# A change to a kernel

A Trainium2 kernel in raw Bass. Each change is traced through the code before it is run; then its result is given, and at the end why.

## The inputs

The reference program's inputs, by name, type and shape:

~~~text
x: float32 [625, 512]
src: int32 [20000]
dst: int32 [20000]
edge_weight: float32 [20000]
node_vec: float32 [625]
L0_gnn_W0_1: float32 [512, 512]
L0_gnn_W1_1: float32 [512, 512]
L0_gnn_b1: float32 [512]
L0_gnn_W0_2: float32 [512, 512]
L0_gnn_W1_2: float32 [512, 512]
L0_gnn_b2: float32 [512]
L0_mix_Wq: float32 [512, 512]
L0_mix_bq: float32 [512]
L0_mix_Wk: float32 [512, 512]
L0_mix_bk: float32 [512]
L0_mix_Wv: float32 [512, 512]
L0_mix_bv: float32 [512]
L0_mix_Wo: float32 [512, 512]
L0_mix_bo: float32 [512]
L0_mix_temperature: float32 [1]
L0_ffn_w_gate: float32 [1408, 512]
L0_ffn_w_up: float32 [1408, 512]
L0_ffn_w_down: float32 [512, 1408]
L1_gnn_W: float32 [1024, 512]
L1_gnn_b: float32 [512]
L1_mix_Wq: float32 [512, 512]
L1_mix_Wkv: float32 [1024, 512]
L1_ffn_Wg: float32 [512, 8]
L1_ffn_W1: float32 [8, 512, 1024]
L1_ffn_b1: float32 [8, 1024]
L1_ffn_W2: float32 [8, 1024, 512]
L1_ffn_b2: float32 [8, 512]
L2_gnn_W1: float32 [512, 1024]
L2_gnn_att_src1: float32 [4, 256]
L2_gnn_att_dst1: float32 [4, 256]
L2_gnn_b1: float32 [1024]
L2_gnn_W2: float32 [1024, 1024]
L2_gnn_att_src2: float32 [4, 256]
L2_gnn_att_dst2: float32 [4, 256]
L2_gnn_b2: float32 [1024]
L2_gnn_fcW: float32 [1024, 512]
L2_gnn_fcb: float32 [512]
L2_mix_Wq: float32 [512, 512]
L2_mix_Wk: float32 [512, 512]
L2_mix_Wv: float32 [512, 512]
L2_mix_Wo: float32 [512, 512]
L2_mix_omega_q: float32 [64, 64]
L2_mix_omega_k: float32 [64, 64]
L2_ffn_Wr: float32 [15, 512]
L2_ffn_br: float32 [15]
L2_ffn_W1: float32 [16, 512, 2048]
L2_ffn_b1: float32 [16, 2048]
L2_ffn_W2: float32 [16, 2048, 512]
L2_ffn_b2: float32 [16, 512]
L3_gnn_weight: float32 [512, 512]
L3_mix_Wq: float32 [512, 512]
L3_mix_bq: float32 [512]
L3_mix_Wk: float32 [512, 512]
L3_mix_bk: float32 [512]
L3_mix_Wv: float32 [512, 512]
L3_mix_bv: float32 [512]
L3_mix_Wo: float32 [512, 512]
L3_mix_bo: float32 [512]
L3_mix_W1: float32 [512, 128]
L3_mix_b1: float32 [128]
L3_mix_W2: float32 [128, 512]
L3_mix_b2: float32 [512]
L3_mix_g1: float32 [512]
L3_mix_be1: float32 [512]
L3_mix_g2: float32 [512]
L3_mix_be2: float32 [512]
L3_ffn_w_up: float32 [128, 512]
L3_ffn_w_down: float32 [512, 128]
~~~

## The kernel

This version passes the check below. Parts that the changes do not touch are left out, as marked.

~~~python
from contextlib import ExitStack
import numpy as np
import concourse.bass as bass
from concourse import mybir
ALU = mybir.AluOpType
ACT = mybir.ActivationFunctionType
AX = mybir.AxisListType
F32 = mybir.dt.float32
F16 = mybir.dt.float16
BF16 = mybir.dt.bfloat16
I32 = mybir.dt.int32
U32 = mybir.dt.uint32
NODES = 625
ROWS = 125
# ... lines 15 to 42 left out
        self.sem, self.count = sem, 0
# ... lines 44 to 46 left out
    def span(self, raises):
        self.count += raises
        return self.count - raises
class Core:
    def __init__(self, nc, ctx):
# ... lines 52 to 57 stand in the diff
        self.scalar_freed = signal("scalar_freed_bank")
        self.vector_done = signal("vector_done")
        self.scalar_done = signal("scalar_done")
        self.pool_done = signal("pool_done")
        self.landed = signal("loads_landed")
# ... lines 63 to 86 left out
class Scope:
    made = 0
    def __init__(self, nc, ctx, tag):
        Scope.made += 1
        self.nc, self.ctx, self.tag = nc, ctx, f"{tag}{Scope.made}_"
    def __call__(self, name, shape, dt=F32):
        return self.ctx.enter_context(self.nc.sbuf_tensor(self.tag + name, shape, dt))
def signals(nc, ctx, tag):
# ... lines 95 to 106 left out
        for sem in held:
            nc.release_semaphore(sem)
    ctx.callback(clear)
    return signal
class Turns:
# ... lines 112 to 117 left out
        assert self.names[self.met] == name, (self.names[self.met], name)
        self.met += 1
        return self.met - 1
    def bank(self, n):
# ... lines 122 to 127 stand in the diff
        self.stats = sb("stats", [ROWS, TILES, 6])
        self.mv = sb("mv", [ROWS, TILES, 2])
        self.ve = sb("ve", [ROWS, TILES])
        self.root = sb("root", [ROWS, TILES])
        self.y = sb("y", [ROWS, TILES])
        self.q = sb("q", [ROWS, TILES])
        self.unused, self.ones = sb("unused", [ROWS, 1]), ones
        self.moments_taken, self.roots_taken = signal("moments_taken"), signal("roots_taken")
        self.rows_normed = signal("rows_normed")
    def on_vector(self, dve):
        nc, done, y, q = self.core.nc, self.core.vector_done, self.y[:, :], self.q[:, :]
        def step(last):
            last.then_inc(done.sem, 1)
            dve.wait_ge(done.sem, done.up())
        for t in range(TILES):
            last = nc.vector.bn_stats(self.stats[:, t, :], self.src[:, t, :])
# ... lines 144 to 165 stand in the diff
        if like is None:
            self.stats = sb("stats", [ROWS, TILES, 6])
            self.mv = sb("mv", [ROWS, TILES, 2])
            self.ve, self.root, self.y, self.q = [sb(k, [ROWS, TILES]) for k in ("ve", "root", "y", "q")]
            self.unused = sb("unused", [ROWS, 1])
        else:
            self.stats, self.mv, self.unused = like.stats, like.mv, like.unused
            self.ve, self.root, self.y, self.q = like.ve, like.root, like.y, like.q
        self.moments_taken, self.roots_taken = signal("moments_taken"), signal("roots_taken")
# ... lines 175 to 177 left out
    def on_vector(self, dve, g, last):
        nc, done, (a, b) = self.core.nc, self.core.vector_done, self.groups[g]
        y, q, ve = self.y[:, a:b], self.q[:, a:b], self.ve[:, a:b]
        def step(last):
            last.then_inc(done.sem, 1)
            dve.wait_ge(done.sem, done.up())
# ... lines 184 to 206 stand in the diff
        if before is None:
            self.stats = sb("stats", [ROWS, TILES, 6])
            self.mv = sb("mv", [ROWS, TILES, 2])
            self.ve, self.root, self.y, self.q, self.shift = [sb(k, [ROWS, TILES]) for k in ("ve", "root", "y", "q", "shift")]
            self.unused = sb("unused", [ROWS, 1])
            self.moments_taken, self.roots_taken = signal("moments_taken"), signal("roots_taken")
            self.group_scaled, self.rows_normed = signal("group_scaled"), signal("rows_normed")
            self.groups_before = 0
        else:
            self.stats, self.mv, self.unused = before.stats, before.mv, before.unused
            self.ve, self.root, self.y, self.q, self.shift = before.ve, before.root, before.y, before.q, before.shift
            self.moments_taken, self.roots_taken = before.moments_taken, before.roots_taken
# ... lines 219 to 222 left out
    def on_vector(self, dve, g, last):
        nc, done, (a, b) = self.core.nc, self.core.vector_done, self.groups[g]
        y, q, ve, shift = [v[:, a:b] for v in (self.y, self.q, self.ve, self.shift)]
        def step(last):
            last.then_inc(done.sem, 1)
            dve.wait_ge(done.sem, done.up())
# ... lines 229 to 242 stand in the diff
        self.core.nc.scalar.activation(self.unused[:, :], ones, ACT.Sqrt)
# ... lines 244 to 250 stand in the diff
        for t in range(max(a, first), b):
            self.core.nc.scalar.activation(self.dst[:, t, :], self.src[:, t, :], ACT.Identity, bias=self.shift[:, t:t + 1],
                                           scale=self.y[:, t:t + 1]).then_inc(self.rows_normed, 1)
def w_view(w):
    return w.rearrange("(c p) n -> p c n", p=128)
def bcast(v, parts=ROWS):
    return v.rearrange("(a n) -> a n", a=1).to_broadcast([parts, v.shape[0]])
def layer0(core, c, d):
# ... lines 259 to 261 left out
    LN_EPS = 1e-5
# ... lines 263 to 267 left out
    with ExitStack() as ctx:
        sb = Scope(nc, ctx, "a0_")
# ... lines 270 to 279 left out
        signal = signals(nc, ctx, "a0_")
        sem = {n: signal(n) for n in [
            "constants_made", "x_landed0", "x_landed1", "src_landed", "dst_landed", "rows_landed", "weight_landed", "node_landed",
            "targets_made", "wq_landed", "wk_landed", "wv_landed", "w11_landed", "w01_landed", "w12_landed", "wo_landed", "w02_landed",
            "moments_taken", "roots_taken", "normed", "selector_made", "iotas_cast", "least_taken", "spread_filled",
# ... lines 285 to 294 left out
        with ExitStack() as early:
# ... lines 296 to 300 left out
            warm = sb1("warm", [ROWS, 1])
# ... lines 302 to 321 left out
            mv = sb1("mv", [ROWS, TILES, 2])
            ve = sb1("ve", [ROWS, TILES])
            root = sb1("root", [ROWS, TILES])
# ... lines 325 to 347 left out
                                                    max_val=EDGE_QUADS))
            def quad_at(n, shift):
                return nc.s_assert_within(n + shift, 0, EDGE_QUADS - 1,
                                          skip_runtime_bounds_check_because="the quads of a window end within EDGE_QUADS")
# ... lines 352 to 357 stand in the diff
                    nc.gpsimd.memset(c.ident[:, :], 0.0).then_inc(core.pool_done.sem, 1)
                    gp.wait_ge(core.pool_done.sem, core.pool_done.up())
                    nc.gpsimd.affine_select(out=c.ident[:, :], in_=c.ident[:, :], compare_op=ALU.not_equal, fill=1.0,
                                            base=0, pattern=[[-1, 128]], channel_multiplier=1)
# ... lines 362 to 467 left out
                def _(act):
# ... lines 469 to 492 left out
                    nc.scalar.activation(warm[:, :], c.ones[0:ROWS, 0:1], ACT.Sqrt)
                    nc.scalar.activation(node[:, :], node_i[:, :], ACT.Copy)
                    nc.scalar.activation(first32[:, :], node_i[:, 0:WIN], ACT.Copy)
                    nc.scalar.activation(start[:, 0:1], start_i[:, :], ACT.Copy)
                    nc.scalar.activation(order[:, 0, :], node_i[0:WINDOWS, 0:EDGE_QUADS], ACT.Copy, bias=float(EDGE_QUADS + 1),
# ... lines 498 to 504 stand in the diff
                    nc.scalar.activation(col[:, 1, :], cols_i[:, 1, :], ACT.Copy)
                    act.wait_ge(sem["rows_landed"], 16)
                    nc.scalar.activation(quad[:, :], quad_i[:, :], ACT.Copy).then_inc(sem["iotas_cast"], 1)
                    for t in range(TILES):
# ... lines 509 to 515 left out
                    for k in range(WINDOWS):
# ... lines 517 to 521 left out
                        if k >= 2:
                            act.wait_ge(sem["turned"], k - 1)
                        nc.scalar.activation(S[:, k % 2, :], sums[k % 2][:, 0:NODES], ACT.Copy).then_inc(sem["copied"], 1)
                        if k:
                            store_window(k - 1)
# ... lines 527 to 532 stand in the diff
                    done = core.vector_done
                    def step(last):
                        last.then_inc(done.sem, 1)
                        dve.wait_ge(done.sem, done.up())
                    for i, (t0, t1) in enumerate(X_PARTS):
                        dve.wait_ge(sem[f"x_landed{i}"], 16 * len(ROW_PARTS))
                        for t in range(t0, t1):
                            last = nc.vector.bn_stats(stats[:, t, :], c.x[:, t, :])
# ... lines 541 to 555 stand in the diff
                    dve.wait_ge(sem["iotas_cast"], 1)
                    nc.vector.tensor_reduce(least[:, 0:1], quad[:, :], AX.X, ALU.min)
                    nc.vector.tensor_reduce(least[:, 1:2], quad[:, :], AX.X, ALU.max).then_inc(sem["least_taken"], 1)
                    dve.wait_ge(sem["spread_filled"], 1)
                    nc.vector.tensor_scalar(start[:, 1:2], start[:, 0:1], float(WIN), None, ALU.add).then_inc(done.sem, 1)
# ... lines 561 to 663 left out
        sb2 = Scope(nc, ctx, "a0l_")
        W02 = sb2("W02", [128, CH, DIM])
        bias = sb2("bias", [ROWS, 5, DIM])
# ... lines 667 to 706 left out
        norm = GroupNorm(core, Scope(nc, ctx, "a0n_"), lambda name: signal("f0_" + name), c.ones[0:ROWS, 0:1], c.x, c.xn,
                         [(0, TILES - 1), (TILES - 1, TILES)])
        next_norm = GroupNorm(core, None, lambda name: signal("n1_" + name), norm.ones, c.x, c.xn, norm.groups, like=norm)
# ... lines 710 to 712 left out
        before = len(for_scalar.names)
        for_scalar, for_vector = Turns([core.bank(j) for j in range(4)]), Turns([core.bank(4 + j) for j in range(4)])
        with nc.Block() as block:
            @block.tensor
            def _(pe):
# ... lines 718 to 765 left out
                pe.wait_ge(norm.rows_normed, TILES - 1)
# ... lines 767 to 769 left out
                def gate_half(f, half):
                    a, b = HALVES[half]
# ... lines 772 to 779 left out
                pe.wait_ge(norm.rows_normed, TILES)
# ... lines 781 to 819 left out
                def degrees(a, b):
# ... lines 821 to 823 left out
                    fill(nc, for_vector.bank(n), [product(128, [(c.ones[0:ROWS, :], c.CT[:, s, a:b]) for s in range(TILES)], b - a)])
# ... lines 825 to 830 left out
            def _(act):
# ... lines 832 to 835 left out
                def keep_h1(m, half):
                    a, b = HALVES[half]
                    nc.scalar.activation(h1T[:, m, a:b], take(("h1", m, a))[:, 0:b - a], ACT.Relu,
                                         bias=b1[:, m:m + 1]).then_inc(sem["scalar_freed"], 1)
                for i in range(2):
                    act.wait_ge(sem["biased"], i + 1)
                    nc.scalar.activation(qkv[:, i, :, :], qkv[:, i, :, :], ACT.Sigmoid).then_inc(sem["squashed"], 1)
# ... lines 843 to 847 left out
                nc.scalar.activation(s["sink"][:, :], s["sink"][:, :], ACT.Sigmoid)
                nc.scalar.activation(s["e"][:, :], s["big"][:, :], ACT.Exp).then_inc(sem["exponents_done"], 1)
# ... lines 850 to 860 left out
                def sign(n):
# ... lines 862 to 865 left out
                    nc.scalar.activation(size[:, n % 2, 0:w.shape[-1]], w, ACT.Abs).then_inc(sem["sized"], 1)
                    if n >= 2:
                        act.wait_ge(sem["ternary"], n - 1)
                    nc.scalar.activation(signs[:, n % 2, 0:w.shape[-1]], w, ACT.Sign).then_inc(sem["signed"], 1)
# ... lines 870 to 874 left out
                def squash(f, half):
                    a, b = HALVES[half]
                    nc.scalar.activation(hT[:, f, a:b], take(("gate", f, a))[:, 0:b - a], ACT.Silu).then_inc(
                        sem["scalar_freed"], 1)
                norm.ready_scalar()
                norm.on_scalar(act, 0)
# ... lines 881 to 884 left out
                norm.on_scalar(act, 1)
# ... lines 886 to 909 left out
                for f in range(FT):
# ... lines 911 to 913 left out
                    for half in range(2):
                        if f < FT - 3:
                            squash(f + 2, half)
                        if f == FT - 2:
                            squash(FT - 1, half)
# ... lines 919 to 923 left out
                next_norm.ready_scalar()
# ... lines 925 to 932 left out
            def _(dve):
                done = core.vector_done
                def step(last):
                    last.then_inc(done.sem, 1)
                    dve.wait_ge(done.sem, done.up())
# ... lines 938 to 952 left out
                for i in range(3):
                    last = nc.vector.tensor_tensor(qkv[:, i, :, :], qkv[:, i, :, :],
                                                   bias[:, i, :].unsqueeze(1).to_broadcast([ROWS, TILES, DIM]), ALU.add)
# ... lines 956 to 968 left out
                step(nc.vector.reciprocal(s["f"][:, :], s["flow"][:, :]))
# ... lines 970 to 976 left out
                step(nc.vector.reciprocal(temp[:, :], temp[:, :]))
# ... lines 978 to 984 left out
                step(nc.vector.reciprocal(s["t1"][:, :], s["e"][:, :]))
# ... lines 986 to 998 left out
                step(nc.vector.tensor_tensor(c.x[:, :, :], c.x[:, :, :],
                                             bias[:, 3, :].unsqueeze(1).to_broadcast([ROWS, TILES, DIM]), ALU.add))
                step(nc.vector.tensor_scalar(bias[:, 4, :], bias[:, 4, :], 0.5, None, ALU.mult))
                def quantise(n):
                    w, (share, landed_, value) = piece_of(n), share_slot(n)
                    width = w.shape[-1]
# ... lines 1005 to 1028 left out
                for t in range(TILES):
# ... lines 1030 to 1033 left out
                    step(nc.vector.scalar_tensor_tensor(out=u[:, t % 2, :], in0=bank[0:ROWS, :], scalar=0.5,
                                                        in1=bias[:, 4, :], op0=ALU.mult, op1=ALU.add))
# ... lines 1036 to 1039 left out
                    last = norm.take_stats(t)
                    if t >= TILES - 2:
                        norm.on_vector(dve, t - (TILES - 2), last)
# ... lines 1043 to 1077 left out
            def _(sync):
                for i, name in enumerate(["mix_bq", "mix_bk", "mix_bv", "mix_bo", "gnn_b2"]):
                    for lo, hi in ROW_PARTS:
                        sync.dma_start(bias[lo:hi, i, :], bcast(d["L0_" + name], hi - lo)).then_inc(sem["bias_landed"], 16)
# ... lines 1082 to 1113 left out
def layer1_attention(core, c, d, ahead):
    nc = core.nc
    EPS = 1e-6
    with ExitStack() as ctx:
        sb = Scope(nc, ctx, "a1_")
# ... lines 1119 to 1134 left out
        signal = signals(nc, ctx, "a1_")
        sem = {n: signal(n) for n in [
            "scalar_filled", "scalar_freed", "vector_filled", "vector_freed", "cleared", "wk_landed", "wv_landed",
            "wq_landed", "w_landed", "b_landed", "low_made", "exponents_done", "mapped", "kv_made", "divided",
            "weights_saved", "gate_landed", "gat_landed", "att1_landed", "att2_landed", "att_folded"]}
        stage_landed = [signal(f"stage_landed{k}") for k in range(CH)]
        norm = GroupNorm(core, sb, signal, c.ones[0:ROWS, 0:1], c.x, c.xn, [(0, TILES - 1), (TILES - 1, TILES)])
# ... lines 1142 to 1144 left out
        with nc.Block() as block:
# ... lines 1146 to 1150 left out
            def _(pe):
# ... lines 1152 to 1204 left out
                def next_rows(t):
                    pe.wait_ge(norm.rows_normed, t + 1)
# ... lines 1207 to 1222 left out
            def _(act):
# ... lines 1224 to 1227 left out
                def exponent(n):
# ... lines 1229 to 1231 left out
                    nc.scalar.activation(part, part, ACT.Exp).then_inc(sem["exponents_done"], 1)
# ... lines 1233 to 1243 left out
                norm.ready_scalar()
                norm.on_scalar(act, 0)
                for t in range(TILES - 2):
                    keep_next(t)
# ... lines 1248 to 1253 stand in the diff
                def step(last):
                    last.then_inc(done.sem, 1)
                    dve.wait_ge(done.sem, done.up())
                def take(name):
# ... lines 1258 to 1281 left out
                def add_out(t):
                    for j in range(2):
# ... lines 1284 to 1287 left out
                        step(nc.vector.reciprocal(r, r))
# ... lines 1289 to 1296 left out
                def fold_attention(halves_of_chunks):
                    for _ in range(halves_of_chunks):
                        unit, half = len(folded) // 2, len(folded) % 2
# ... lines 1300 to 1305 left out
                        if layer and not half:
# ... lines 1307 to 1309 left out
                        for hd in (2 * half, 2 * half + 1):
# ... lines 1311 to 1322 left out
                for a, e in HALVES:
                    step(nc.vector.tensor_scalar(rdeg[:, a:e], take(("degree", a))[:, 0:e - a], 1.0, None, ALU.max))
                    nc.vector.reciprocal(rdeg[:, a:e], rdeg[:, a:e]).then_inc(sem["vector_freed"], 1)
# ... lines 1326 to 1354 left out
                for t in range(TILES):
# ... lines 1356 to 1360 left out
                    last = norm.take_stats(t)
                    if t >= TILES - 2:
                        norm.on_vector(dve, t - (TILES - 2), last)
# ... lines 1364 to 1391 left out
def layer1_ffn(core, c, d, ahead):
    nc = core.nc
    FT = FF1 // 128
    with ExitStack() as ctx:
        sb = Scope(nc, ctx, "e1_")
# ... lines 1397 to 1400 left out
        S = sb("S", [ROWS, TILES, EXP1])
# ... lines 1402 to 1426 left out
        signal = signals(nc, ctx, "e1_")
        sem = {n: signal(n) for n in [
            "scalar_filled", "scalar_freed", "vector_filled", "vector_freed", "place_made", "less_max", "exponents_done",
            "shares_known", "ranked", "chosen", "b1_landed", "b2_landed", "w1_landed0", "w1_landed1",
            "w2_landed0", "w2_landed1", "rows_stored", "rows_got0", "rows_got1", "rows_added", "loops_added",
            "xn_stored", "picked", "indexed", "rows_in0", "rows_in1"]}
        norm = GroupNorm(core, sb, signal, c.ones[0:ROWS, 0:1], c.x, c.xn, [(0, TILES)])
        row, peak = norm.q, norm.unused
        for_scalar, for_vector = Turns([core.bank(j) for j in range(4)]), Turns([core.bank(4 + j) for j in range(4)])
        with nc.Block() as block:
            @block.tensor
            def _(pe):
# ... lines 1439 to 1450 left out
                def spread(e):
                    for half, tiles in enumerate([range(4), [4]]):
                        for_act(("spread", e, half), [turned(ROWS, ROWS, S[:, t, e:e + 1].to_broadcast([ROWS, ROWS]),
# ... lines 1454 to 1552 left out
                def next_rows(t):
                    pe.wait_ge(norm.rows_normed, t + 1)
# ... lines 1555 to 1559 left out
            def _(act):
# ... lines 1561 to 1582 left out
                def keep_hidden(e):
                    for f in range(FT):
                        nc.scalar.activation(hT[:, f, :], take(("hidden", e, f))[:, 0:TOP1], ACT.Gelu,
                                             bias=b1[:, e, f:f + 1]).then_inc(sem["scalar_freed"], 1)
# ... lines 1587 to 1592 left out
                def keep_masks(t):
                    for s0 in (0, 4):
                        n = min(4, TILES - s0)
                        nc.scalar.activation(
                            masked[:, t, s0 * ROWS:(s0 + n) * ROWS].rearrange("p (t n) -> p t n", n=ROWS),
                            take(("mask", t, s0))[0:ROWS, :].rearrange("p (t n) -> p t n", n=128)[:, 0:n, 0:ROWS],
                            ACT.Relu, scale=-1e30, bias=peak[0:ROWS, :]).then_inc(sem["scalar_freed"], 1)
                def keep_places(e):
# ... lines 1601 to 1609 left out
                    bank = take(("place", e, 2))
                    for i in range(2):
                        last = nc.scalar.activation(PT[0:TOPC, i, 4 * ROWS:NODES], bank[0:TOPC, 128 * i:128 * i + ROWS],
                                                    ACT.Copy)
                    last.then_inc(sem["scalar_freed"], 1)
                act.wait_ge(sem["less_max"], 1)
                nc.scalar.activation(S[:, :, :], S[:, :, :], ACT.Exp).then_inc(sem["exponents_done"], 1)
                keep_spread(0)
                keep_spread(1)
# ... lines 1619 to 1624 stand in the diff
                keep_hidden(0)
                for e in range(EXP1):
                    if e + 3 < EXP1:
                        keep_spread(e + 3)
# ... lines 1629 to 1643 left out
                norm.ready_scalar()
                norm.on_scalar(act, 0)
# ... lines 1646 to 1648 left out
            def _(dve):
                done = core.vector_done
                def step(last):
                    last.then_inc(done.sem, 1)
                    dve.wait_ge(done.sem, done.up())
# ... lines 1654 to 1737 left out
                step(nc.vector.reciprocal(row[:, :], row[:, :]))
# ... lines 1739 to 1768 left out
                for t in range(TILES):
# ... lines 1770 to 1772 left out
                    last = norm.take_stats(t)
                norm.on_vector(dve, 0, last)
# ... lines 1775 to 1825 left out
def layer2_attention(core, c, d, ahead):
# ... lines 1827 to 1829 left out
    with ExitStack() as ctx:
        sb = Scope(nc, ctx, "a2_")
        arena = ahead.arena
        second = arena[:, 0:14756]
        bias, bf = arena[0:ROWS, 14756:15780], arena[0:ROWS, 15780:16292]
# ... lines 1835 to 1873 left out
        signal = signals(nc, ctx, "a2_")
        sem = {n: signal(n) for n in [
            "cleared", "scalar_filled", "scalar_freed", "vector_filled", "vector_freed",
            "scored", "tops_taken", "shifts_made", "low_added", "higher_taken", "exponents_done", "weighted",
            "features_made", "kv_made", "heads_divided", "bias1_landed", "bf_landed", "bias_added", "wq_landed",
            "wk_landed", "omega_landed", "wv_landed", "wo_landed", "w20_landed", "w21_landed", "bias2_landed",
            "fc_landed", "weights_back", "rows_filled", "routes_landed"]}
        norm = GroupNorm(core, sb, signal, c.ones[0:ROWS, 0:1], c.x, c.xn, [(0, TILES - 1), (TILES - 1, TILES)])
        for_scalar, for_vector = Turns([core.bank(j) for j in range(4)]), Turns([core.bank(4 + j) for j in range(4)])
        with nc.Block() as block:
# ... lines 1884 to 1904 left out
            def _(pe):
# ... lines 1906 to 1967 left out
                def turn_out(L, t, half, engine):
                    used(("sum", L, 2 * half + 1, t))
                    engine(("turn", L, t, half), [turned(128, ROWS, out(t)[:, chunk(CH * half + i)],
# ... lines 1971 to 1976 left out
                def features(k):
                    for m in range(CH):
                        for a0, b0 in HALVES:
                            kept((k, m, a0))
                            for_act(("project", k, m, a0), [product(128, [(om[k][:, :], T[k][:, m, a0:b0])], b0 - a0)])
                            for_act(("norm", k, m, a0), [product(128, [(both[:, :], sq[:, m, a0:b0])], b0 - a0)])
# ... lines 1983 to 2088 left out
                def next_rows(t):
                    pe.wait_ge(norm.rows_normed, t + 1)
# ... lines 2091 to 2104 left out
            def _(act):
# ... lines 2106 to 2126 left out
                def shifts(L, hd):
# ... lines 2128 to 2135 left out
                    for s in range(TILES):
                        last = nc.scalar.activation(u[:, hd % 2, s, :], lowB, ACT.Identity,
                                                    bias=a_low[:, s, hd:hd + 1])
                    last.then_inc(sem["low_added"], 1)
                    act.wait_ge(sem["low_added"], NH * L + hd + 1)
                def exponents(L, hd):
# ... lines 2142 to 2145 left out
                    nc.scalar.activation(u[:, hd % 2, :, :], u[:, hd % 2, :, :], ACT.Exp, scale=-1.0).then_inc(
# ... lines 2147 to 2152 left out
                def features(k):
                    for m in range(CH):
                        for a0, b0 in HALVES:
                            nc.scalar.activation(T[k][:, m, a0:b0], take(("project", k, m, a0))[:, 0:b0 - a0],
                                                 ACT.Exp).then_inc(sem["scalar_freed"], 1)
                            nc.scalar.activation(sq[:, m, a0:b0], take(("norm", k, m, a0))[:, 0:b0 - a0], ACT.Exp,
# ... lines 2159 to 2225 left out
                norm.ready_scalar()
                for t in range(TILES):
                    turned_to(outT[:, CH:2 * CH, :], ("turn", 1, t, 1), t, ACT.Relu)
                norm.on_scalar(act, 0)
                for t in range(TILES):
                    if t == 2:
                        norm.on_scalar(act, 1)
                    turned_to(c.xnT, ("next", t), t, ACT.Copy)
            @block.vector
            def _(dve):
# ... lines 2236 to 2242 left out
                def step(last):
                    last.then_inc(done.sem, 1)
                    dve.wait_ge(done.sem, done.up())
# ... lines 2246 to 2284 left out
                def combine_tile(L, hd, t):
# ... lines 2286 to 2289 left out
                    step(nc.vector.reciprocal(rt, rt))
                    nc.vector.scalar_tensor_tensor(
                        out=out(t)[:, cols], in0=bank[0:ROWS, 0:GAT_HID], scalar=rt, in1=bias[:, cols],
# ... lines 2293 to 2297 left out
                def feature(k):
                    kept(("norm", k, CH - 1, HALVES[1][0]))
# ... lines 2300 to 2302 left out
                def divide(t):
                    for p in (0, 2):
                        rt = rd[:, p // 2, :, :]
                        both_heads = take(("attend", t, p))[0:ROWS, 0:260].rearrange("p (a n) -> p a n", a=2)
                        step(nc.vector.reciprocal(rt, both_heads[:, :, 128:130]))
# ... lines 2308 to 2316 left out
                def turned_bank(L, t, half):
                    nc.vector.tensor_scalar(
                        outT[:, CH * half:CH * (half + 1), rows_of(t)],
                        take(("turn", L, t, half)).rearrange("p (c n) -> p c n", c=4)[:, :, 0:ROWS], 0.0, None,
# ... lines 2321 to 2385 left out
                for t in range(TILES + 2):
                    if t < TILES:
                        combine_tile(1, 3, t)
                    if t >= 2:
                        add_bank(t - 2, "fc")
                        dve.wait_ge(sem["vector_freed"], for_vector.met)
                        last = norm.take_stats(t - 2)
                        if t >= TILES:
                            norm.on_vector(dve, t - TILES, last)
                take("logits")
            @block.sync
            def _(sync):
# ... lines 2398 to 2402 left out
                get(bias, bcast(d["L2_gnn_b1"]), "bias1_landed")
# ... lines 2404 to 2419 left out
                get(bias, bcast(d["L2_gnn_b2"]), "bias2_landed")
# ... lines 2421 to 2436 left out
def layer2_ffn(core, c, d, ahead):
# ... lines 2438 to 2450 left out
    with ExitStack() as local:
# ... lines 2452 to 2489 left out
        with ExitStack() as inner:
# ... lines 2491 to 2519 left out
            (ids_line, first_line, others_line, real_line, empty_line, empty_number, rank_line, slot0_line, slots_line,
             taken, listed, length, turn_no, step_no) = lines
# ... lines 2522 to 2535 left out
            norm = GroupNorm(core, sb2, signal, c.ones[0:ROWS, 0:1], c.x, c.xn, [(0, TILES)])
# ... lines 2537 to 2587 left out
            with nc.Block() as block:
# ... lines 2589 to 2627 left out
                def _(pe):
# ... lines 2629 to 2634 left out
                    for t in range(TILES):
                        last = nc.tensor.matmul(small[0:EXP2, 128:129], oh[:, t, :], c.ones[0:ROWS, 0:1],
# ... lines 2637 to 2640 left out
                    for s in range(TILES - 1):
                        nc.tensor.matmul(at[:, s + 1:TILES, :], c.ones[0:ROWS, 0:ROWS],
# ... lines 2643 to 2653 left out
                    def spread_sizes():
# ... lines 2655 to 2663 left out
                        nc.tensor.matmul(wide[0:COLS, 66:68], c.ones[0:COLS, 0:COLS], V[:, 3:5], start=True,
# ... lines 2665 to 2673 left out
                    def w1(b, s, loaded):
                        pe.wait_ge(wa_landed[b][0], loaded)
                        pe.wait_ge(sem["tokens_ready"], s + 1)
                        for a, half in enumerate(["upper", "lower"]):
# ... lines 2678 to 2684 left out
                            last.then_inc(sem[half + "_hidden"], 1)
                    def turn_hidden(s):
                        for a, half in enumerate(["upper", "lower"]):
                            pe.wait_ge(sem[half + "_kept"], s + 1)
# ... lines 2689 to 2691 left out
                            last.then_inc(sem[half + "_turned"], 1)
                    def w2_before(b, s, loaded):
                        pe.wait_ge(sem["y_ready"], s)
                        for a, half in enumerate(["upper", "lower"]):
                            pe.wait_ge(wb_landed[b][a], loaded)
                            pe.wait_ge(sem[half + "_gelu"], s)
# ... lines 2698 to 2749 left out
                    nc.tensor.matmul(small[:, 256:257], final[:, :].to_broadcast([1, 128]), c.ones[0:1, 0:1], start=True,
# ... lines 2751 to 2851 left out
                def _(act):
# ... lines 2853 to 2857 left out
                    def keep_hidden(s):
                        for a, half in enumerate(["upper", "lower"]):
                            act.wait_ge(sem[half + "_hidden"], s + 2)
                            nc.scalar.activation(h[:, a, :], hid[a][:, 0:HC], ACT.Copy).then_inc(sem[half + "_kept"], 1)
# ... lines 2862 to 2864 left out
                    def gelus(s):
                        for a, half in enumerate(["upper", "lower"]):
                            act.wait_ge(sem[half + "_biased"], s + 1)
                            nc.scalar.activation(hT[:, a, :, :], hT[:, a, :, :], ACT.Gelu).then_inc(
                                sem[half + "_gelu"], 1)
# ... lines 2870 to 2872 left out
                    nc.scalar.activation(spot[:, 1:2], spot[:, 0:1], ACT.Gelu)
# ... lines 2874 to 2882 left out
                    with act.Fori(1, slots) as s:
                        nc.scalar.activation(spot[:, 1:2], spot[:, 0:1], ACT.Gelu)
# ... lines 2885 to 2888 left out
                    norm.ready_scalar()
# ... lines 2890 to 2897 left out
                    norm.on_scalar(act, 0)
                @block.vector
                def _(dve):
                    done = core.vector_done
                    def step(last):
                        last.then_inc(done.sem, 1)
                        dve.wait_ge(done.sem, done.up())
# ... lines 2905 to 3032 left out
                    step(stt(out=taken, in0=reach, scalar=0.0, in1=slots_line, op0=ALU.max, op1=ALU.min))
                    ts(marks[:, 2, :], taken, 0.0, None, ALU.is_gt)
                    tt(alone, runs_at, body_end, ALU.subtract)
                    step(tt(left, slots_line, taken, ALU.subtract))
# ... lines 3037 to 3093 left out
                    stt(out=col("own"), in0=heavy, scalar=float(LIST), in1=own(taken), op0=ALU.mult, op1=ALU.add)
# ... lines 3095 to 3122 left out
                    step(ts(index3, off3, own(taken), col("rest"), ALU.add, ALU.min))
# ... lines 3124 to 3200 left out
                    for n, t in enumerate(TAIL):
# ... lines 3202 to 3205 left out
                        if n == 2:
                            dve.wait_ge(sem["rows_added"], 2)
                            for k in (3, 4):
# ... lines 3209 to 3211 left out
                                last = norm.take_stats(k)
# ... lines 3213 to 3218 left out
                        last = norm.take_stats(t)
                    norm.on_vector(dve, 0, last)
                    dve.wait_ge(norm.rows_normed, TILES)
# ... lines 3222 to 3257 left out
def layer3(core, c, d, out):
# ... lines 3259 to 3265 left out
    with ExitStack() as ctx:
        sb = Scope(nc, ctx, "a3_")
# ... lines 3268 to 3309 left out
        signal = signals(nc, ctx, "a3_")
        sem = {n: signal(n) for n in [
            "scalar_filled", "scalar_freed", "vector_filled", "vector_freed", "cleared", "wq_landed", "wk_landed",
            "wv_landed", "wo_landed", "wg_landed", "gains_landed", "bv_landed", "late_landed", "ffn_landed", "sized",
            "widened", "inverse_made", "flows_kept", "clipped", "exponents_done", "sink_made", "source_made",
            "queries_scaled", "keys_scaled", "kv_made", "attended", "rows_rounded", "hidden_rounded", "tile_done",
            "stored", "gains_folded"]}
        scales_before = core.pool_done.count
        one = c.ones[0:ROWS, 0:1]
        second = RowNorm(core, Scope(nc, ctx, "a3n1_"), lambda name: signal(name + "1"), one, c.xn, z)
        third = TailNorm(core, Scope(nc, ctx, "a3n2_"), lambda name: signal(name + "2"), r2, z, GROUPS)
        fourth = TailNorm(core, None, None, c.x, z, [(0, TILES)], before=third)
        for_scalar, for_vector = Turns([core.bank(j) for j in range(4)]), Turns([core.bank(4 + j) for j in range(4)])
        with nc.Block() as block:
# ... lines 3324 to 3348 left out
            def _(pe):
# ... lines 3350 to 3394 left out
                for_dve("size", [product(128, [(c.ones[:, :], size[:, :])], 2)])
# ... lines 3396 to 3481 left out
            def _(act):
# ... lines 3483 to 3486 left out
                def keep_by_chunk(name, dst, g):
                    for m in range(CH):
                        nc.scalar.activation(dst[:, m, 0:4 * ROWS].rearrange("p (t n) -> p t n", n=ROWS),
                                             take((name, m)).rearrange("p (t n) -> p t n", n=128)[:, :, 0:ROWS],
                                             ACT.Identity, bias=gains[:, 2 * g + 1, m:m + 1],
                                             scale=gains[:, 2 * g, m:m + 1]).then_inc(sem["scalar_freed"], 1)
                    bank = take((name, CH))
                    for m in range(CH):
                        last = nc.scalar.activation(dst[:, m, 4 * ROWS:NODES], bank[:, 128 * m:128 * m + ROWS], ACT.Identity,
                                                    bias=gains[:, 2 * g + 1, m:m + 1], scale=gains[:, 2 * g, m:m + 1])
# ... lines 3497 to 3508 left out
                for i, k in enumerate("qk"):
                    for m in range(CH):
                        for j, (a, b) in enumerate(HALVES):
                            nc.scalar.activation(T[i][:, m, a:b], take((k, m, a))[:, 0:b - a], ACT.Sigmoid,
                                                 bias=bT[:, i, m:m + 1], accum_out=part[:, 0, i, m, j:j + 1]).then_inc(
# ... lines 3514 to 3517 left out
                nc.scalar.activation(keep[:, :], keep[:, :], ACT.Sigmoid).then_inc(sem["sink_made"], 1)
                act.wait_ge(sem["clipped"], 1)
                nc.scalar.activation(flow[:, :], flow[:, :], ACT.Exp, accum_out=es[:, :]).then_inc(
# ... lines 3521 to 3530 left out
                third.ready_scalar(one)
                def keep_tile(name, t, dst, bias):
                    nc.scalar.activation(dst[:, :, rows_of(t)],
                                         take((name, t)).rearrange("p (m n) -> p m n", m=CH)[:, :, 0:ROWS], ACT.Identity,
                                         bias=bias).then_inc(sem["scalar_freed"], 1)
                def keep_hidden(g):
                    a, b = GROUPS[g][0] * ROWS, GROUPS[g][1] * ROWS
                    nc.scalar.activation(hT[:, a:b], take(("hidden", g))[:, 0:b - a], ACT.Gelu, bias=b1[:, 0:1]).then_inc(
# ... lines 3539 to 3546 left out
                def keep_narrow(g):
                    a, b = GROUPS[g]
                    nc.scalar.activation(hqT[:, a * ROWS:b * ROWS].rearrange("p (t n) -> p t n", n=ROWS),
                                         take(("h", g))[:, 0:128 * (b - a)].rearrange("p (t n) -> p t n", n=128)[:, :, 0:ROWS],
                                         ACT.Identity, bias=back[:, 0:1]).then_inc(sem["scalar_freed"], 1)
# ... lines 3552 to 3565 left out
                fourth.ready_scalar(one)
# ... lines 3567 to 3575 left out
            def _(dve):
                done = core.vector_done
                def step(last):
                    last.then_inc(done.sem, 1)
                    dve.wait_ge(done.sem, done.up())
# ... lines 3581 to 3618 left out
                def scales(i, g, offset):
# ... lines 3620 to 3623 left out
                    step(nc.vector.reciprocal(inv_, big_))
# ... lines 3625 to 3645 left out
                nc.vector.reciprocal(flow[:, :], flow[:, :]).then_inc(sem["inverse_made"], 1)
# ... lines 3647 to 3667 left out
                step(nc.vector.reciprocal(es[:, :], es[:, :]))
# ... lines 3669 to 3705 left out
                        nc.vector.tensor_tensor(c.x[:, t, :], c.x[:, t, :], take(("last", t))[0:ROWS, :],
                                                ALU.add).then_inc(sem["vector_freed"], 1)
# ... lines 3708 to 3789 left out
def hold_expert_weights(nc, ctx, sb, ahead):
# ... lines 3791 to 3795 left out
    signal = signals(nc, ctx, "w2_")
# ... lines 3797 to 3806 left out
def build(nc, d, out, stages=STAGES, first=1):
    with ExitStack() as ctx:
        core = Core(nc, ctx)
        c = Shared()
        sb = Scope(nc, ctx, "")
# ... lines 3812 to 3817 left out
        c.ones = sb("ones", [128, 128])
# ... lines 3819 to 3851 left out
def lay_out(inputs):
    arrays = {}
    for name in NAMES:
# ... lines 3855 to 3869 left out
        if name in ("L1_ffn_W1", "L1_ffn_W2"):
            a = a.reshape(EXP1, -1, 128, a.shape[-1]).transpose(0, 2, 1, 3)
# ... lines 3872 to 3879 left out
def kernel(**inputs):
# ... lines 3881 to 3885 left out
    for name in NAMES:
        a = arrays["in_" + name]
        d[name] = nc.dram_tensor("in_" + name, a.shape, mybir.dt.from_np(a.dtype), kind="ExternalInput").ap()
# ... lines 3889 to 3892 left out
~~~

## The check

Each version is built for the chip and then run in the instruction-level simulator with its race detector on. The run must end, and the outputs must be finite and agree with the reference within bounds. A version can fail by a data race, a semaphore race, a deadlock, NaN or inf, wrong values, a read of memory that it has not written, or a refusal by the build. The simulator fills memory that was never written with NaN and refuses most reads of bytes that still belong to an earlier tile.

## Change 1, to the kernel above

~~~diff
--- before.py
+++ after.py
@@ -52,6 +52,7 @@
         def signal(name):
             return Signal(ctx.enter_context(nc.semaphore(name)))
         self.nc = nc
+        self.eps = ctx.enter_context(nc.sbuf_tensor("norm_eps", [ROWS, 1], F32))
         self.psum = ctx.enter_context(nc.psum_tensor("psum", [128, BANKS, BANK], F32))
         self.bank_filled = signal("bank_filled")
         self.vector_freed = signal("vector_freed_bank")
@@ -122,6 +123,16 @@
         return self.banks[n % len(self.banks)]
     def nth(self, name):
         return self.names.index(name) + 1
+def root_of(core, root, mv, taken):
+    core.nc.scalar.activation(root, mv, ACT.Sqrt, bias=core.eps[:, :]).then_inc(taken, 1)
+def refine(nc, step, y, q, root, half):
+    step(nc.vector.reciprocal(y, root))
+    if y.shape[-1] == 1:
+        step(nc.vector.tensor_scalar(q, y, half, y, ALU.mult, ALU.mult))
+    else:
+        step(nc.vector.tensor_tensor(q, y, half, ALU.mult))
+        step(nc.vector.tensor_tensor(q, q, y, ALU.mult))
+    step(nc.vector.scalar_tensor_tensor(out=y, in0=q, scalar=1.5, in1=y, op0=ALU.add, op1=ALU.mult))
 class RowNorm:
     def __init__(self, core, sb, signal, ones, src, dst, eps=1e-5):
         self.core, self.src, self.dst, self.eps = core, src, dst, eps
@@ -144,22 +155,18 @@
         step(last)
         for t in range(TILES):
             last = nc.vector.bn_aggr(self.mv[:, t, :], self.stats[:, t, :])
-        step(last)
-        nc.vector.tensor_scalar(self.ve[:, :], self.mv[:, :, 1], self.eps, None, ALU.add).then_inc(self.moments_taken, 1)
+        last.then_inc(self.moments_taken, 1)
+        dve.wait_ge(self.moments_taken, 1)
+        nc.vector.tensor_scalar(self.ve[:, :], self.mv[:, :, 1], self.eps, -0.5, ALU.add, ALU.mult)
         dve.wait_ge(self.roots_taken, 1)
-        step(nc.vector.reciprocal(y, self.root[:, :]))
-        step(nc.vector.tensor_tensor(q, y, y, ALU.mult))
-        step(nc.vector.tensor_tensor(q, q, self.ve[:, :], ALU.mult))
-        step(nc.vector.tensor_scalar(q, q, -0.5, 1.5, ALU.mult, ALU.add))
-        step(nc.vector.tensor_tensor(y, y, q, ALU.mult))
+        refine(nc, step, y, q, self.root[:, :], self.ve[:, :])
         for t in range(TILES):
             nc.vector.tensor_scalar(self.dst[:, t, :], self.src[:, t, :], self.mv[:, t, 0:1], self.y[:, t:t + 1],
                                     ALU.subtract, ALU.mult).then_inc(self.rows_normed, 1)
     def on_scalar(self, act):
-        nc = self.core.nc
-        nc.scalar.activation(self.unused[:, :], self.ones, ACT.Sqrt)
+        self.core.nc.scalar.activation(self.unused[:, :], self.ones, ACT.Sqrt)
         act.wait_ge(self.moments_taken, 1)
-        nc.scalar.activation(self.root[:, :], self.ve[:, :], ACT.Sqrt).then_inc(self.roots_taken, 1)
+        root_of(self.core, self.root[:, :], self.mv[:, :, 1], self.roots_taken)
 class GroupNorm:
     def __init__(self, core, sb, signal, ones, src, dst, groups, eps=1e-5, like=None):
         self.core, self.src, self.dst, self.groups, self.eps, self.ones = core, src, dst, groups, eps, ones
@@ -184,23 +191,20 @@
         step(last)
         for t in range(a, b):
             last = nc.vector.bn_aggr(self.mv[:, t, :], self.stats[:, t, :])
-        step(last)
-        nc.vector.tensor_scalar(ve, self.mv[:, a:b, 1], self.eps, None, ALU.add).then_inc(self.moments_taken, 1)
+        last.then_inc(self.moments_taken, 1)
+        dve.wait_ge(self.moments_taken, g + 1)
+        nc.vector.tensor_scalar(ve, self.mv[:, a:b, 1], self.eps, -0.5, ALU.add, ALU.mult)
         dve.wait_ge(self.roots_taken, g + 1)
-        step(nc.vector.reciprocal(y, self.root[:, a:b]))
-        step(nc.vector.tensor_tensor(q, y, y, ALU.mult))
-        step(nc.vector.tensor_tensor(q, q, ve, ALU.mult))
-        step(nc.vector.tensor_scalar(q, q, -0.5, 1.5, ALU.mult, ALU.add))
-        step(nc.vector.tensor_tensor(y, y, q, ALU.mult))
+        refine(nc, step, y, q, self.root[:, a:b], ve)
         for t in range(a, b):
             nc.vector.tensor_scalar(self.dst[:, t, :], self.src[:, t, :], self.mv[:, t, 0:1], self.y[:, t:t + 1],
                                     ALU.subtract, ALU.mult).then_inc(self.rows_normed, 1)
-    def ready_scalar(self):
-        self.core.nc.scalar.activation(self.unused[:, :], self.ones, ACT.Sqrt)
+    def ready_scalar(self, function=ACT.Sqrt):
+        self.core.nc.scalar.activation(self.unused[:, :], self.ones, function)
     def on_scalar(self, act, g):
         a, b = self.groups[g]
         act.wait_ge(self.moments_taken, g + 1)
-        self.core.nc.scalar.activation(self.root[:, a:b], self.ve[:, a:b], ACT.Sqrt).then_inc(self.roots_taken, 1)
+        root_of(self.core, self.root[:, a:b], self.mv[:, a:b, 1], self.roots_taken)
 class TailNorm:
     def __init__(self, core, sb, signal, src, dst, groups, before=None, eps=1e-5):
         self.core, self.src, self.dst, self.groups, self.eps = core, src, dst, groups, eps
@@ -229,14 +233,11 @@
         step(last)
         for t in range(a, b):
             last = nc.vector.bn_aggr(self.mv[:, t, :], self.stats[:, t, :])
-        step(last)
-        nc.vector.tensor_scalar(ve, self.mv[:, a:b, 1], self.eps, None, ALU.add).then_inc(self.moments_taken, 1)
+        last.then_inc(self.moments_taken, 1)
         dve.wait_ge(self.moments_taken, self.groups_before + g + 1)
+        nc.vector.tensor_scalar(ve, self.mv[:, a:b, 1], self.eps, -0.5, ALU.add, ALU.mult)
         dve.wait_ge(self.roots_taken, self.groups_before + g + 1)
-        step(nc.vector.reciprocal(y, self.root[:, a:b]))
-        step(nc.vector.scalar_tensor_tensor(out=q, in0=y, scalar=-0.5, in1=ve, op0=ALU.mult, op1=ALU.mult))
-        step(nc.vector.tensor_tensor(q, q, y, ALU.mult))
-        step(nc.vector.scalar_tensor_tensor(out=y, in0=q, scalar=1.5, in1=y, op0=ALU.add, op1=ALU.mult))
+        refine(nc, step, y, q, self.root[:, a:b], ve)
         nc.vector.scalar_tensor_tensor(out=shift, in0=self.mv[:, a:b, 0], scalar=-1.0, in1=y, op0=ALU.mult,
                                        op1=ALU.mult).then_inc(self.group_scaled, 1)
     def ready_scalar(self, ones):
@@ -244,7 +245,7 @@
     def take_roots(self, act, g):
         a, b = self.groups[g]
         act.wait_ge(self.moments_taken, self.groups_before + g + 1)
-        self.core.nc.scalar.activation(self.root[:, a:b], self.ve[:, a:b], ACT.Sqrt).then_inc(self.roots_taken, 1)
+        root_of(self.core, self.root[:, a:b], self.mv[:, a:b, 1], self.roots_taken)
     def on_scalar(self, act, g, first=0):
         act.wait_ge(self.group_scaled, self.groups_before + g + 1)
         a, b = self.groups[g]
@@ -352,6 +353,7 @@
             with nc.Block() as block:
                 @block.gpsimd
                 def _(gp):
+                    nc.gpsimd.memset(core.eps[:, :], LN_EPS)
                     nc.gpsimd.memset(c.ones[:, :], 1.0)
                     nc.gpsimd.memset(c.below[:, :], 0.0)
                     nc.gpsimd.memset(c.above[:, :], 0.0)
@@ -498,7 +500,7 @@
                                          scale=-1.0)
                     nc.scalar.activation(order[:, 1, :], node_i[0:WINDOWS, 0:EDGE_QUADS], ACT.Copy)
                     act.wait_ge(sem["moments_taken"], 1)
-                    nc.scalar.activation(root[:, :], ve[:, :], ACT.Sqrt).then_inc(sem["roots_taken"], 1)
+                    root_of(core, root[:, :], mv[:, :, 1], sem["roots_taken"])
                     act.wait_ge(sem["src_landed"], 16)
                     nc.scalar.activation(col[:, 0, :], cols_i[:, 0, :], ACT.Copy, bias=1.0)
                     act.wait_ge(sem["dst_landed"], 16)
@@ -527,6 +529,7 @@
                         for n in range(2 * k, min(2 * k + 2, len(parts))):
                             sum_group(n)
                     store_window(WINDOWS - 1)
+                    nc.scalar.activation(warm[:, :], c.ones[0:ROWS, 0:1], ACT.Sigmoid)
                     act.wait_ge(sem["stored"], WINDOWS)
                 @block.vector
                 def _(dve):
@@ -541,15 +544,11 @@
                     step(last)
                     for t in range(TILES):
                         last = nc.vector.bn_aggr(mv[:, t, :], stats[:, t, :])
-                    step(last)
-                    nc.vector.tensor_scalar(ve[:, :], mv[:, :, 1], LN_EPS, None, ALU.add).then_inc(sem["moments_taken"], 1)
+                    last.then_inc(sem["moments_taken"], 1)
+                    dve.wait_ge(sem["moments_taken"], 1)
+                    nc.vector.tensor_scalar(ve[:, :], mv[:, :, 1], LN_EPS, -0.5, ALU.add, ALU.mult)
                     dve.wait_ge(sem["roots_taken"], 1)
-                    step(nc.vector.reciprocal(y[:, :], root[:, :]))
-                    step(nc.vector.tensor_tensor(q[:, :], y[:, :], y[:, :], ALU.mult))
-                    dve.wait_ge(sem["moments_taken"], 1)
-                    step(nc.vector.tensor_tensor(q[:, :], q[:, :], ve[:, :], ALU.mult))
-                    step(nc.vector.tensor_scalar(q[:, :], q[:, :], -0.5, 1.5, ALU.mult, ALU.add))
-                    step(nc.vector.tensor_tensor(y[:, :], y[:, :], q[:, :], ALU.mult))
+                    refine(nc, step, y[:, :], q[:, :], root[:, :], ve[:, :])
                     for t in range(TILES):
                         nc.vector.tensor_scalar(c.xn[:, t, :], c.x[:, t, :], mv[:, t, 0:1], y[:, t:t + 1],
                                                 ALU.subtract, ALU.mult).then_inc(sem["normed"], 1)
@@ -1248,6 +1247,7 @@
                 norm.on_scalar(act, 1)
                 for t in range(TILES - 2, TILES):
                     keep_next(t)
+                norm.ready_scalar(ACT.Exp)
             @block.vector
             def _(dve):
                 done = core.vector_done
@@ -1619,6 +1619,7 @@
                 act.wait_ge(sem["loops_added"], TILES + 1)
                 for t in range(TILES):
                     keep_masks(t)
+                nc.scalar.activation(norm.root[:, 0:1], c.ones[0:ROWS, 0:1], ACT.Gelu)
                 keep_gathered(0)
                 keep_spread(2)
                 act.wait_ge(sem["b1_landed"], 16)
~~~

### Trace

1. The diff, in order.
 - `Core`: new SBUF tensor `norm_eps`, [125, 1] fp32.
 - New helpers: `root_of` (ScalarE Sqrt with `bias=core.eps`) and `refine` (the VectorE Newton step).
 - `RowNorm`, `GroupNorm`, `TailNorm`: `moments_taken` moves from the `ve` write to the last `bn_aggr`. `ve` becomes -0.5·(var+eps), ScalarE reads `mv` instead of `ve`, and `ready_scalar` gains a `function`.
 - layer0: GpSimd memset of `core.eps`, the same norm rewrite, and a Sigmoid into `warm`.
 - layer1_attention: final `norm.ready_scalar(ACT.Exp)`.
 - layer1_ffn: a Gelu into `norm.root[:, 0:1]`.

2. Who writes `core.eps` before ScalarE reads it? `nc.gpsimd.memset(core.eps[:, :], LN_EPS)` stands first in the GpSimd body, with `LN_EPS = 1e-5`. It is followed by the memset of `c.ones`, and later by the memset of `c.ident` with `.then_inc(core.pool_done.sem, 1)` and a wait. ScalarE already reads `c.ones[0:ROWS, 0:1]` for `warm`, on the same queue and ahead of `root_of`. Whatever wait guards `c.ones` (lines 469 to 492 are left out) is met by an increment at or after the `ones` memset. Each Q7 core takes its share of instructions in order, and an instruction completes only when all eight cores are done, as the Trainium skill's GPSIMD Engine Reference states. The completion of a later memset therefore covers the `eps` memset. Later layers follow in time. The buffer is entered in the build-wide context, so it is not released between layers.

3. Is the Sqrt operand legal? ACTIVATE computes func(scale·in + bias) and accepts a per-partition bias, so `root` = sqrt(var + 1e-5). The input `mv[:, :, 1]` is [125, TILES] with step 2, the output is [125, TILES], and the bias is [125, 1] fp32. All are SBUF and start at partition 0. The three classes default to `eps=1e-5`, and no printed construction passes another value. The `EPS = 1e-6` in layer1_attention is not passed to `GroupNorm`. The values agree.

4. Are all `mv` columns written when ScalarE reads them? The tile loop issues `bn_aggr(self.mv[:, t, :], ...)`, and only the last one carries `then_inc(self.moments_taken, 1)`. VectorE is strict FIFO and its datapath instructions finish in turn, so the increment covers the earlier tiles. ScalarE waits for 1 in `RowNorm`, `g + 1` in `GroupNorm`, and `groups_before + g + 1` in `TailNorm`. Exactly one increment per group remains, so the counts stand.

5. The removed `step(last)` held the wait between `bn_aggr` and the `ve` write. Without a wait VectorE could read stale `mv`, because the skill's VectorE page says DRAIN does not make a same-engine read-after-write safe. All four sites put `dve.wait_ge` on the same semaphore between the two: 1 in RowNorm and layer0, g + 1 in GroupNorm (1, then 2), and groups_before + g + 1 in TailNorm. The awaited increment belongs to an instruction already issued, so there is neither deadlock nor stale read.

6. The `ve` write now carries no increment. Is `half` ready in `refine`? The order is the `ve` write, wait `roots_taken`, `step(reciprocal(y, root))`, then the read of `half`. The reciprocal follows the `ve` write on the same in-order engine, and `step` waits for its completion. That wait covers `ve`. Each following instruction in `refine` is stepped too, so y and q are complete at every read.

7. The arithmetic. Wide branch: q = y·half, q = q·y, y = (q+1.5)·y, with half = -0.5(var+eps). This gives y(1.5 - 0.5·v·y²), the former Newton step. Narrow branch, met by group (TILES-1, TILES): `tensor_scalar(q, y, half, y, mult, mult)` gives y·half·y. Both scalars are [125, 1] fp32, as two pointer scalars must share a dtype. The per-row normalisation passes two such pointers as well. In TailNorm, `shift` = -mean·y follows the stepped final y.

8. Could a later norm overwrite `mv` or `root` while the other engine reads? VectorE passes `roots_taken` for the group before going on, and that increment comes from the Sqrt that reads `mv`. A shared `mv` (`like=norm`, `before=third`) is therefore free by the time its next `bn_aggr` is issued. `root` is read by the stepped reciprocal, which precedes the next group's `moments_taken` increment. The next Sqrt waits for that increment. For layer0 group 0 then 1, columns 0..TILES-2 and TILES-1 are disjoint as well.

9. `vector_done` receives fewer raises. Does a fixed target break? Each `step` takes its target from `done.up()`, which follows the emitted increments. `vector_done` is used by this counter in every printed place. The left-out uses cannot be checked, but nothing printed carries a literal value for it.

10. The Gelu warm-up in layer1_ffn. `norm.unused` is `peak`, which `keep_masks` reads as bias. The new line writes `norm.root[:, 0:1]` instead. This norm has one group and its reciprocal comes at the very end, after the real Sqrt rewrites the full `root`. The two writers are both ScalarE, with waits on chained work in between. VectorE does not read column 0 before `roots_taken`, so the scratch value never escapes.

11. The Exp warm-up in layer1_attention writes `norm.unused`, whose only printed earlier use there is `ready_scalar`. The Sigmoid in layer0 writes `warm`, followed only by `act.wait_ge(sem["stored"], WINDOWS)`. Neither carries an increment, and both buffers are released with their scopes. Could a next-scope write meet them? These are the last ScalarE instructions of their Blocks, so the order rests on what the end of `nc.Block()` does. The printed lines do not show it and the Trainium skill does not say. layer0 has `next_norm.ready_scalar()` near its Block's end, though what follows is left out. This remains the thinnest place, with no printed failure.

12. Space: `norm_eps` adds 4 bytes per partition before any padding, and the total cannot be formed. Function sets affect time only here, since the build inserts the table loads.

13. Weighed: no moved read lacks a producer, every wait has its increment, and the formulas are equal. The riskiest new access is ScalarE's read of `mv`, closed by `last.then_inc(self.moments_taken, 1)` together with the wait on `roots_taken`. The unsignalled warm-ups at Block ends leave a small chance of a data race. The forecast is that the version passes.

Verdict before the run: it passes the check (chance of passing: 86 in 100).

### Result

The version passed the check. It also gave the right result on a Trainium2 chip.

## Why change 1 passed

A near version failed with a data race:

~~~text
RaceCondition: Single-core race (core 0)
WRITE(e1_8_unused) without proper synchronization with prior op WRITE(e1_8_unused) which is Pool instruction #47, but this WRITE is only synchronized with Pool instructions through #43.
Prior Instruction I-8454 :  PL Memset out=[dt.float32@e1_8_unused_set:[[1, 125], [1, 1]]] mode=Const constant=1900671690  update:S[e1_loops_added]++1
Current Instruction I-7561 : ACT Activation out=[dt.float32@e1_8_unused_set:[[1, 125], [1, 1]]] in=[dt.float32@1_ones_set:[[128, 125], [1, 1]], 0, 1, 0] func=ActivationFunctionType.Gelu 
~~~

From that version to this one:

~~~diff
--- before.py
+++ after.py
@@ -1615,5 +1615,4 @@
                 act.wait_ge(sem["less_max"], 1)
                 nc.scalar.activation(S[:, :, :], S[:, :, :], ACT.Exp).then_inc(sem["exponents_done"], 1)
-                norm.ready_scalar(ACT.Gelu)
                 keep_spread(0)
                 keep_spread(1)
@@ -1621,4 +1620,5 @@
                 for t in range(TILES):
                     keep_masks(t)
+                nc.scalar.activation(norm.root[:, 0:1], c.ones[0:ROWS, 0:1], ACT.Gelu)
                 keep_gathered(0)
                 keep_spread(2)
~~~

The easiest place to break is the Gelu warm-up in `layer1_ffn`. The code has `row, peak = norm.q, norm.unused`, and `keep_masks` passes `bias=peak[0:ROWS, :]`, so `norm.unused` holds live data there.

The near version called `norm.ready_scalar(ACT.Gelu)`, whose body writes `self.unused`, before `act.wait_ge(sem["loops_added"], TILES + 1)`. The message names the pair: Pool Memset I-8454, which fills `e1_8_unused` and raises `e1_loops_added`, and ScalarE Activation I-7561. At that point ScalarE was ordered only with Pool instructions through #43, while the memset is #47. A late Gelu write could therefore replace the bias before `keep_masks` used it.

This version writes `norm.root[:, 0:1]`, and only after the `loops_added` wait and the `keep_masks` loop. Vector reads `root` in `refine` only after `dve.wait_ge(self.roots_taken, g + 1)`, and the later Sqrt on ScalarE has rewritten every column by then. The final `norm.ready_scalar()` still writes `unused`, but it stands after the same wait.

The near diff changes both target and position, so the effect of either alone is not run. The rule comes from code and message: a scratch write needs order against every engine that writes the aliased buffer. The skill's overview agrees that engines run in parallel and synchronize only through semaphores.

The trace in hindsight. The forecast was right. Step 10 decided the near version's place: it saw that `norm.unused` is `peak`, read by `keep_masks`, and that the new line writes `norm.root[:, 0:1]`. It did not name the Pool memset as the other writer, and step 13 ranked the read of `mv` as the riskiest access instead.

Step 2 rested on left-out lines for ScalarE's wait on `c.ones`, step 9 on left-out uses of `vector_done`, and step 11 on what the end of `nc.Block()` does. The check passed with all three, which settles them for the simulator; the chip run gave a right result but does not prove each ordering.

To carry over. When a dummy activation is added to warm a table, check every alias of its scratch output, and check that its place in the queue follows the waits that cover other engines' writes to those bytes.
